# A change to a kernel

A Trainium2 kernel in Tile for eight cores. Each change is traced through the code before it is run; then its result is given, and at the end why.

## The reference

~~~python
import numpy as np
import jax
import jax.numpy as jnp
def _softmax(x, axis=-1):
    return jax.nn.softmax(x, axis=axis)
def _gelu(x):
    return jax.nn.gelu(x, approximate=True)
def _silu(x):
    return jax.nn.silu(x)
def _sigmoid(x):
    return jax.nn.sigmoid(x)
def _layernorm(x, axis=-1, eps=1e-05):
    m = jnp.mean(x, axis=axis, keepdims=True)
    v = jnp.var(x, axis=axis, keepdims=True)
    return (x - m) / jnp.sqrt(v + eps)
def _scatter_add(tgt, idx, src, axis=0):
    return tgt.at[idx].add(src)
def _segment_sum(src, seg, n):
    return jax.ops.segment_sum(src, seg, n)
kernel_name = 'mk_macaron_d1_jaxref_r8_aeec90'
def setup_float32(seed: int=0):
    np.random.seed(seed)
    _w = jnp.asarray
    def _L0_attn_setup():
        import jax, jax.numpy as jnp
        import numpy as np
        B, L, D, P = (4, 512, 128, 32)
        EPS = 1e-08
        def _feature_map(x):
            return jax.nn.elu(x) + 1.0
        key = jax.random.key(0)
        kx, kq, kk, kv, kp = jax.random.split(key, 5)
        x = jax.random.normal(kx, (B, L, D), dtype=jnp.float32)
        scale = 1.0 / np.sqrt(D)
        Wq = jax.random.uniform(kq, (D, D), jnp.float32, -scale, scale)
        Wk = jax.random.uniform(kk, (D, D), jnp.float32, -scale, scale)
        Wv = jax.random.uniform(kv, (D, D), jnp.float32, -scale, scale)
        g = jax.random.normal(kp, (D, P), dtype=jnp.float32)
        proj, _ = jnp.linalg.qr(g, mode='reduced')
        return {'x': x, 'Wq': Wq, 'Wk': Wk, 'Wv': Wv, 'proj': proj}
    _L0_attn_in = _L0_attn_setup()
    def _L0_ffn_setup():
        import jax, jax.numpy as jnp
        import numpy as np
        D_MODEL = 128
        D_FF = 512
        N_EXPERTS = 4
        key = jax.random.key(0)
        ks = jax.random.split(key, 8)
        s_in = 1.0 / np.sqrt(D_MODEL)
        s_ff = 1.0 / np.sqrt(D_FF)
        x = jax.random.normal(ks[0], (4, 256, D_MODEL), dtype=jnp.float32)
        W1 = jax.random.uniform(ks[1], (N_EXPERTS, D_MODEL, D_FF), jnp.float32, -s_in, s_in)
        b1 = jax.random.uniform(ks[2], (N_EXPERTS, D_FF), jnp.float32, -s_in, s_in)
        W2 = jax.random.uniform(ks[3], (N_EXPERTS, D_FF, D_MODEL), jnp.float32, -s_ff, s_ff)
        b2 = jax.random.uniform(ks[4], (N_EXPERTS, D_MODEL), jnp.float32, -s_ff, s_ff)
        Wg = jax.random.uniform(ks[5], (D_MODEL, N_EXPERTS), jnp.float32, -s_in, s_in)
        bg = jax.random.uniform(ks[6], (N_EXPERTS,), jnp.float32, -s_in, s_in)
        return {'x': x, 'W1': W1, 'b1': b1, 'W2': W2, 'b2': b2, 'Wg': Wg, 'bg': bg}
    _L0_ffn_in = _L0_ffn_setup()
    _d = {'L0_attn_x': _L0_attn_in['x'], 'L0_attn_Wq': _L0_attn_in['Wq'], 'L0_attn_Wk': _L0_attn_in['Wk'], 'L0_attn_Wv': _L0_attn_in['Wv'], 'L0_attn_proj': _L0_attn_in['proj'], 'L0_ffn_W1': _L0_ffn_in['W1'], 'L0_ffn_b1': _L0_ffn_in['b1'], 'L0_ffn_W2': _L0_ffn_in['W2'], 'L0_ffn_b2': _L0_ffn_in['b2'], 'L0_ffn_Wg': _L0_ffn_in['Wg'], 'L0_ffn_bg': _L0_ffn_in['bg']}
    _x0 = _d['L0_attn_x']
    _d['L0_attn_x'] = jax.random.normal(jax.random.fold_in(jax.random.key(0), 1), (2, 2048, 128), dtype=_x0.dtype)
    del _x0
    return _d
def reference_float32(L0_attn_x, L0_attn_Wq, L0_attn_Wk, L0_attn_Wv, L0_attn_proj, L0_ffn_W1, L0_ffn_b1, L0_ffn_W2, L0_ffn_b2, L0_ffn_Wg, L0_ffn_bg):
    def _L0_attn_ref(x, Wq, Wk, Wv, proj):
        import jax, jax.numpy as jnp
        import numpy as np
        B, L, D, P = (4, 512, 128, 32)
        EPS = 1e-08
        def _feature_map(x):
            return jax.nn.elu(x) + 1.0
        q = jnp.einsum('bld,ed->ble', x, Wq)
        k = jnp.einsum('bld,ed->ble', x, Wk)
        v = jnp.einsum('bld,ed->ble', x, Wv)
        q_prime = _feature_map(q @ proj)
        k_prime = _feature_map(k @ proj)
        kv = jnp.einsum('blp,bld->bpd', k_prime, v)
        num = jnp.einsum('blp,bpd->bld', q_prime, kv)
        z = 1.0 / (jnp.sum(q_prime, axis=-1, keepdims=True) + EPS)
        return num * z
    def _L0_ffn_ref(x, W1, b1, W2, b2, Wg, bg):
        import jax, jax.numpy as jnp
        import numpy as np
        D_MODEL = 128
        D_FF = 512
        N_EXPERTS = 4
        gate_logits = jnp.einsum('bld,de->ble', x, Wg) + bg
        idx = jnp.argmax(jax.nn.softmax(gate_logits, axis=-1), axis=-1)
        h = jnp.einsum('bld,edf->belf', x, W1) + b1[None, :, None, :]
        h = jax.nn.gelu(h, approximate=False)
        y = jnp.einsum('belf,efd->beld', h, W2) + b2[None, :, None, :]
        onehot = jax.nn.one_hot(idx, N_EXPERTS, dtype=x.dtype)
        out = jnp.einsum('beld,ble->bld', y, onehot)
        return out
    x = L0_attn_x
    x = x + 0.5 * _L0_ffn_ref(_layernorm(x, axis=-1), L0_ffn_W1, L0_ffn_b1, L0_ffn_W2, L0_ffn_b2, L0_ffn_Wg, L0_ffn_bg)
    x = x + _L0_attn_ref(_layernorm(x, axis=-1), L0_attn_Wq, L0_attn_Wk, L0_attn_Wv, L0_attn_proj)
    x = x + 0.5 * _L0_ffn_ref(_layernorm(x, axis=-1), L0_ffn_W1, L0_ffn_b1, L0_ffn_W2, L0_ffn_b2, L0_ffn_Wg, L0_ffn_bg)
    return x
_drawn_inputs = setup_float32
def setup_float32(seed=0):
    import zlib
    import numpy as np
    out = dict(_drawn_inputs(seed))
    spreads = {}
    factors = {}
    for name, (base, spread) in spreads.items():
        noise = np.random.default_rng([zlib.crc32(name.encode()), seed]).standard_normal(out[name].shape)
        drawn = base * np.exp(spread * noise) if base else spread * noise
        out[name] = jnp.asarray(drawn.astype(out[name].dtype))
    for name, factor in factors.items():
        out[name] = (out[name] * factor).astype(out[name].dtype)
    return out
def setup_inputs():
    return {k: jnp.asarray(v).astype(jnp.bfloat16) for k, v in setup_float32(0).items()}
def reference(**inputs):
    out = reference_float32(**{k: v.astype(jnp.float32) for k, v in inputs.items()})
    return jax.tree.map(lambda v: v.astype(jnp.bfloat16), out)
~~~

## The kernel

This version passes the check below.

~~~python
import numpy as np
import ml_dtypes
from concourse import bass, mybir
BF = mybir.dt.bfloat16
F32 = mybir.dt.float32
ALU = mybir.AluOpType
ACT = mybir.ActivationFunctionType
AX = mybir.AxisListType
PS = bass.MemoryType.PSUM
def input_shard_spec():
    return {"L0_attn_x": (None, ("core_a", "core_b", "hbm"), None)}
def _tables():
    ident = np.eye(128, dtype=np.float32)
    cen = np.eye(128, dtype=np.float32)
    cen[127, :] = -1.0
    cen[:, 127] = 0.0
    return np.concatenate([ident, cen], axis=1).astype(ml_dtypes.bfloat16)
def kernel(tc, ins, outs):
    nc = tc.nc
    out = outs[0]
    V, S, G, T = nc.vector, nc.scalar, nc.gpsimd, nc.tensor
    groups = [list(range(8))]
    with (
        tc.tile_pool(name="const", bufs=1) as cp,
        tc.tile_pool(name="work", bufs=2) as wp,
        tc.tile_pool(name="ps_y", bufs=1, space=PS) as py,
    ):
        ybank = [py.tile([128, 512], F32, name=f"ybank{i}") for i in range(2)]
        mbank = [py.tile([128, 512], F32, name=f"mbank{i}") for i in range(2)]
        hb = [py.tile([128, 1024], F32, name=f"hb{i}") for i in range(2)]
        ctr = {"y": 0, "m": 0, "h": 0, "c": 0}
        def hslot(n):
            ctr["h"] += 1
            return hb[ctr["h"] % 2][:, 0:n]
        def cslot():
            ctr["c"] += 1
            return (hb[0], hb[1], mbank[0], mbank[1])[ctr["c"] % 4][:, 0:512]
        def pmt(dt=F32):
            h = mbank[ctr["m"] % 2]
            ctr["m"] += 1
            return h[:] if dt == F32 else h[:].bitcast(BF)
        def yt():
            ctr["y"] += 1
            return ybank[ctr["y"] % 2][:, 0:256].rearrange("p (c d) -> p c d", c=2)
        tab_d = nc.inline_tensor(_tables(), name="tables")
        xin = cp.tile([128, 2, 2, 128], BF, name="xin")
        nc.sync.dma_start(out=xin[:, 0], in_=ins["L0_attn_x"][0].rearrange("(p c) d -> p c d", c=2))
        tab = cp.tile([128, 256], BF, name="tab")
        nc.sync.dma_start(out=tab[:], in_=tab_d[:, :])
        ident, cen = tab[:, 0:128], tab[:, 128:256]
        w1 = [cp.tile([128, 2, 512], BF, name=f"w1_{i}") for i in range(2)]
        w1p = cp.tile([128, 4, 512], BF, name="w1p")
        nc.sync.dma_start(out=w1[0][:], in_=ins["L0_ffn_W1"][0:2].rearrange("e d f -> d e f"))
        nc.sync.dma_start(out=w1[1][:], in_=ins["L0_ffn_W1"][2:4].rearrange("e d f -> d e f"))
        wsrc = cp.tile([128, 512], BF, name="wsrc")
        V.memset(wsrc[:], 0.0)
        actw = cp.tile([128, 8], F32, name="actw")
        S.activation(actw[:], wsrc[:, 0:8], ACT.Gelu)
        wgh = cp.tile([128, 2, 4], BF, name="wgh")
        V.memset(wgh[:], 0.0)
        xnT = [cp.tile([128, 256], BF, name=f"xnT{i}") for i in range(2)]
        for i in range(2):
            V.memset(xnT[i][:], 1.0)
        row0 = cp.tile([128, 128], BF, name="row0")
        V.memset(row0[:], 0.0)
        V.memset(row0[0:1], 1.0)
        b2r = cp.tile([128, 4, 128], BF, name="b2r")
        V.memset(b2r[:], 0.0)
        G.dma_start(out=xin[:, 1], in_=ins["L0_attn_x"][1].rearrange("(c p) d -> p c d", c=2))
        G.dma_start(out=w1p[127:128], in_=ins["L0_ffn_b1"][:, :].unsqueeze(0))
        wg = cp.tile([128, 4], BF, name="wg")
        nc.sync.dma_start(out=wg[:], in_=ins["L0_ffn_Wg"][:, :])
        nc.sync.dma_start(out=wgh[127:128, 0, :], in_=ins["L0_ffn_bg"][:].unsqueeze(0))
        w2 = [cp.tile([128, 2, 4, 128], BF, name=f"w2_{i}") for i in range(2)]
        nc.sync.dma_start(out=w2[0][:], in_=ins["L0_ffn_W2"][0:2].rearrange("e (p c) d -> p e c d", c=4))
        nc.sync.dma_start(out=b2r[0:1], in_=ins["L0_ffn_b2"][:, :].unsqueeze(0))
        nc.sync.dma_start(out=w2[1][:], in_=ins["L0_ffn_W2"][2:4].rearrange("e (p c) d -> p e c d", c=4))
        proj = cp.tile([128, 32], BF, name="proj")
        nc.sync.dma_start(out=proj[:], in_=ins["L0_attn_proj"][:, :])
        wqkv = cp.tile([128, 3, 128], BF, name="wqkv")
        for i, nm in enumerate(("Wk", "Wq", "Wv")):
            nc.sync.dma_start(out=wqkv[:, i], in_=ins["L0_attn_" + nm][:, :])
        mhalf = cp.tile([128, 2], F32, name="mhalf")
        G.memset(mhalf[:], -0.5)
        kfp = [cp.tile([128, 2, 128], BF, name=f"kfp{i}") for i in range(2)]
        for i in range(2):
            V.memset(kfp[i][:], 0.0)
        def warm(n, cols=512):
            p = hslot(512)
            for _ in range(n):
                T.matmul(p[:, 0:cols], lhsT=wsrc[:, 0:128], rhs=wsrc[:, 0:cols], start=True, stop=True)
        def stats1(x):
            st = wp.tile([128, 2, 6], F32, name="st")
            for c in range(2):
                V.bn_stats(st[:, c], x[:, c])
            return st
        def stats2(st):
            mv = wp.tile([128, 2, 2], F32, name="mv")
            for c in range(2):
                V.bn_aggr(mv[:, c], st[:, c])
            ve = wp.tile([128, 2], F32, name="ve")
            G.tensor_scalar(ve[:], mv[:, :, 1], 1e-5, None, ALU.add)
            rs = wp.tile([128, 2], F32, name="rs")
            G.tensor_tensor(rs[:], ve[:], mhalf[:], ALU.pow)
            return mv, rs
        def stats(x):
            return stats2(stats1(x))
        def apply(x, mv, rs):
            xn = wp.tile([128, 2, 128], BF, name="xn")
            for c in range(2):
                V.tensor_scalar(xn[:, c], x[:, c], mv[:, c, 0:1], rs[:, c : c + 1], ALU.subtract, ALU.mult)
            return xn
        def transposed(xn):
            pt = pmt(BF)
            for c in range(2):
                T.transpose(pt[:, c * 128 : (c + 1) * 128], xn[:, c], ident)
            return pt[:, 0:256]
        def evac_xnT(b, pt):
            V.tensor_copy(xnT[b][0:127], pt[0:127])
        gs = {}
        def W1(b, e, defer=False):
            hp = hslot(1024)
            for fc in range(4):
                T.matmul(hp[:, fc * 256 : (fc + 1) * 256], lhsT=w1p[:, e, fc::4], rhs=xnT[b][:], start=True, stop=True)
            g = wp.tile([128, 4, 256], BF, name=f"g{e}")
            def act():
                S.activation(g[:].rearrange("p a b -> p (a b)"), hp, ACT.Gelu)
            gs[b, e] = g
            if defer:
                return act
            act()
        def gate(b):
            xT = xnT[b]
            lg = pmt()
            for c in range(2):
                for k in range(2):
                    T.matmul(lg[:, c * 4 : c * 4 + 4], lhsT=xT[:, c * 128 : (c + 1) * 128], rhs=wgh[:, k], start=(k == 0), stop=(k == 1))
            lv = lg[:, 0:8].rearrange("p (c e) -> p c e", c=2)
            mx = wp.tile([128, 2], F32, name="mx")
            V.tensor_reduce(mx[:], lv, AX.X, ALU.max)
            m1 = wp.tile([128, 2, 4], F32, name="m1")
            V.tensor_tensor(m1[:], lv, mx[:].unsqueeze(2).broadcast_to([128, 2, 4]), ALU.is_ge)
            n = wp.tile([128, 2, 2], F32, name="n")
            G.tensor_scalar(n[:], m1[:, :, 1:3], -1.0, 1.0, ALU.mult, ALU.add)
            P = wp.tile([128, 2, 4], F32, name="P")
            G.memset(P[:, :, 0:1], 0.5)
            G.tensor_scalar(P[:, :, 1:2], m1[:, :, 0:1], -0.5, 0.5, ALU.mult, ALU.add)
            G.tensor_tensor(P[:, :, 2:3], P[:, :, 1:2], n[:, :, 0:1], ALU.mult)
            G.tensor_tensor(P[:, :, 3:4], P[:, :, 2:3], n[:, :, 1:2], ALU.mult)
            m = wp.tile([128, 2, 4], F32, name="m")
            G.tensor_tensor(m[:], m1[:], P[:], ALU.mult)
            return m
        def W2(b, e):
            yp = yt()
            g = gs[b, e]
            T.matmul(yp, lhsT=row0[:], rhs=b2r[:, e].unsqueeze(1).broadcast_to([128, 2, 128]), start=True, stop=False, skip_group_check=True)
            for c in range(2):
                for fc in range(4):
                    T.matmul(
                        yp[:, c],
                        lhsT=g[:, fc, c * 128 : (c + 1) * 128],
                        rhs=w2[e // 2][:, e % 2, fc],
                        start=False,
                        stop=(c == 1 and fc == 3),
                        skip_group_check=True,
                    )
            return yp
        def comb1(yp, e, m, acc, y, c):
            V.scalar_tensor_tensor(y[:, c], yp[:, c], m[:, c, e : e + 1], acc[:, c], ALU.mult, ALU.add)
        def comb(yp, e, m, acc, y):
            for c in range(2):
                comb1(yp, e, m, acc, y, c)
        def subm(x, mv, act):
            xc = wp.tile([128, 2, 128], BF, name="xc")
            for c in range(2):
                if act:
                    S.activation(xc[:, c], x[:, c], ACT.Identity, bias=mv[:, c, 0:1], scale=-1.0)
                else:
                    V.tensor_scalar(xc[:, c], x[:, c], mv[:, c, 0:1], -1.0, ALU.subtract, ALU.mult)
            return xc
        def qkv(pt, act):
            xT = wp.tile([128, 256], BF, name="xTa")
            if act:
                S.copy(xT[:], pt)
            else:
                V.tensor_copy(xT[:], pt)
            pp = pmt()
            kq = pp[:, 0:128].rearrange("p (s c k) -> p s c k", s=2, c=2)
            for c in range(2):
                T.matmul(kq[:, :, c, :], lhsT=xT[:, c * 128 : (c + 1) * 128], rhs=wall[:, 0:64].rearrange("p (s k) -> p s k", s=2), start=True, stop=True)
            vp = pmt()
            for c in range(2):
                T.matmul(vp[:, c * 128 : 128 + c * 128], lhsT=xT[:, c * 128 : (c + 1) * 128], rhs=wall[:, 64:192], start=True, stop=True)
            return pp, vp
        def feat_h(pp, rs, pool):
            hs = wp.tile([128, 2, 2, 32], F32, name="hs")
            V.tensor_tensor(
                hs[:],
                pp[:, 0:128].rearrange("p (s c k) -> p s c k", s=2, c=2),
                rs[:].unsqueeze(1).unsqueeze(3).broadcast_to([128, 2, 2, 32]),
                ALU.mult,
            )
            hf = hs[:].rearrange("p s c k -> p (s c k)")
            t = wp.tile([128, 128], F32, name="t")
            S.activation(t[:], hf, ACT.Tanh, scale=-0.5)
            rl = wp.tile([128, 2, 64], F32, name="rl")
            (G if pool else V).tensor_scalar(rl[:].rearrange("p s k -> p (s k)"), hf, 0.0, -1.0, ALU.max, ALU.add)
            return t, rl
        def feat_e(t):
            V.tensor_scalar(t[:], t[:], 0.0, 1.0, ALU.max, ALU.add)
            ek = wp.tile([128, 2, 64], F32, name="ek")
            V.reciprocal(ek[:, 0], t[:, 0:64])
            return ek
        def feat_x(ek, t):
            V.reciprocal(ek[:, 1], t[:, 64:128])
        def feat_k(b, ek, rl):
            V.scalar_tensor_tensor(
                kfp[b][:, :, 0:32],
                ek[:, 0].rearrange("p (c k) -> p c k", c=2), 2.0,
                rl[:, 0].rearrange("p (c k) -> p c k", c=2), ALU.mult, ALU.add,
            )
        def vals(vp, rs, act):
            v = wp.tile([128, 2, 128], BF, name="v")
            if act:
                for c in range(2):
                    S.mul(v[:, c], vp[:, c * 128 : 128 + c * 128], rs[:, c : c + 1])
            else:
                V.tensor_tensor(
                    v[:],
                    vp[:, 0:256].rearrange("p (c d) -> p c d", c=2),
                    rs[:].unsqueeze(2).broadcast_to([128, 2, 128]),
                    ALU.mult,
                )
            return v
        def kvmm(b, v):
            kv = pmt()
            for c in range(2):
                T.matmul(kv[:, 0:128], lhsT=kfp[b][:, c], rhs=v[:, c], start=(c == 0), stop=(c == 1))
            return kv
        def kvsend(b, kv, act):
            kvs = wp.tile([32, 128], BF, name="kvs")
            if act:
                S.copy(kvs[:], kv[0:32, 0:128])
            else:
                V.tensor_copy(kvs[:], kv[0:32, 0:128])
            inc = cc.remote_dma_broadcast_einops(every[b][:], kvs[:], remote_sem=cc.sems[b], repeat="R (h p) f -> S (R p) h f", sizes={"h": 2})
            cc.wait_inc(cc.sems[b], inc, acquire=[every[b][:]])
        def qfeat(ek, rl):
            qf = wp.tile([128, 4, 16], BF, name="qf")
            V.scalar_tensor_tensor(qf[:].rearrange("p a k -> p (a k)"), ek[:, 1], 2.0, rl[:, 1], ALU.mult, ALU.add)
            return qf
        def qrep(qf):
            qr = wp.tile([128, 4, 8, 16], BF, name="qr")
            V.tensor_copy(qr[:], qf[:].unsqueeze(2).broadcast_to([128, 4, 8, 16]))
            return qr
        def zsum(qf):
            z = wp.tile([128, 2], F32, name="z")
            V.tensor_reduce(z[:], qf[:].rearrange("p (c h) k -> p c (h k)", c=2), AX.X, ALU.add)
            return z
        def zeps(z):
            V.tensor_scalar(z[:], z[:], 1e-8, None, ALU.add)
        def zrec(z):
            V.reciprocal(z[:], z[:])
        def qtrans(qz, act):
            qT = wp.tile([128, 4, 128], BF, name="qT")
            pt = pmt(BF)
            for c in range(2):
                for h in range(2):
                    i = 2 * c + h
                    T.transpose(
                        pt[:, i * 128 : i * 128 + 128],
                        qz[:, i].rearrange("p r k -> p (r k)"),
                        ident,
                    )
            if act:
                S.copy(qT[:].rearrange("p a b -> p (a b)"), pt[:, 0:512])
            else:
                V.tensor_copy(qT[:].rearrange("p a b -> p (a b)"), pt[:, 0:512])
            return qT
        def attn_num(b, qT):
            nm = pmt()
            for c in range(2):
                for h in range(2):
                    T.matmul(nm[:, c * 128 : c * 128 + 128], lhsT=qT[:, 2 * c + h], rhs=every[b][:, h], start=(h == 0), stop=(h == 1))
            return nm[:, 0:256]
        def attn_add(nm, z, x, y, c):
            V.scalar_tensor_tensor(y[:, c], nm[:, c * 128 : (c + 1) * 128], z[:, c : c + 1], x[:, c], ALU.mult, ALU.add)
        def send_out(b):
            inc = cc.remote_dma_broadcast_einops(gat[:], x3[b][:].rearrange("p c d -> p (c d)"), remote_sem=cc.sems[2], repeat="R p f -> S p R f")
            cc.wait_inc(cc.sems[2], inc, acquire=[gat[:]])
            nc.sync.dma_start(out=out[b].rearrange("(r p c) d -> p r (c d)", r=8, c=2), in_=gat[:])
        def send_chunk(c):
            inc = cc.remote_dma_broadcast_einops(gac[c][:], x3[1][:, c], remote_sem=cc.sems[3 + c], repeat="R (p two) f -> S p R (two f)", sizes={"two": 2})
            cc.wait_inc(cc.sems[3 + c], inc, acquire=[gac[c][:]])
            nc.sync.dma_start(out=out[1].rearrange("(r c q two) d -> c q r (two d)", r=8, c=2, two=2)[c], in_=gac[c][:])
        def stats_c(x, c):
            st = wp.tile([128, 6], F32, name="stc")
            V.bn_stats(st[:], x[:, c])
            mv = wp.tile([128, 2], F32, name="mvc")
            V.bn_aggr(mv[:], st[:])
            ve = wp.tile([128, 1], F32, name="vec")
            G.tensor_scalar(ve[:], mv[:, 1:2], 1e-5, None, ALU.add)
            rs = wp.tile([128, 1], F32, name="rsc")
            G.tensor_tensor(rs[:], ve[:], mhalf[:, 0:1], ALU.pow)
            return mv, rs
        def apply_c(x, c, mv, rs):
            xn = wp.tile([128, 128], BF, name="xnc")
            V.tensor_scalar(xn[:], x[:, c], mv[:, 0:1], rs[:], ALU.subtract, ALU.mult)
            return xn
        def trans_c(xn, c):
            pt = pmt(BF)[:, 0:128]
            T.transpose(pt, xn[:], ident)
            return pt
        def evac_c(pt, c):
            V.tensor_copy(xnT[1][0:127, c * 128 : (c + 1) * 128], pt[0:127])
        def gate_c(c):
            lg = pmt()
            for k in range(2):
                T.matmul(lg[:, 0:4], lhsT=xnT[1][:, c * 128 : (c + 1) * 128], rhs=wgh[:, k], start=(k == 0), stop=(k == 1))
            mx = wp.tile([128, 1], F32, name="mxc")
            V.tensor_reduce(mx[:], lg[:, 0:4], AX.X, ALU.max)
            m1 = wp.tile([128, 4], F32, name="m1c")
            V.tensor_tensor(m1[:], lg[:, 0:4], mx[:].broadcast_to([128, 4]), ALU.is_ge)
            n = wp.tile([128, 2], F32, name="nc")
            G.tensor_scalar(n[:], m1[:, 1:3], -1.0, 1.0, ALU.mult, ALU.add)
            P = wp.tile([128, 4], F32, name="Pc")
            G.memset(P[:, 0:1], 0.5)
            G.tensor_scalar(P[:, 1:2], m1[:, 0:1], -0.5, 0.5, ALU.mult, ALU.add)
            G.tensor_tensor(P[:, 2:3], P[:, 1:2], n[:, 0:1], ALU.mult)
            G.tensor_tensor(P[:, 3:4], P[:, 2:3], n[:, 1:2], ALU.mult)
            m = wp.tile([128, 4], F32, name="mc")
            G.tensor_tensor(m[:], m1[:], P[:], ALU.mult)
            return m
        def W1c(e, c):
            hp = cslot()
            for fc in range(4):
                T.matmul(hp[:, fc * 128 : (fc + 1) * 128], lhsT=w1p[:, e, fc::4], rhs=xnT[1][:, c * 128 : (c + 1) * 128], start=True, stop=True)
            g = wp.tile([128, 4, 128], BF, name=f"gc{e}")
            S.activation(g[:].rearrange("p a b -> p (a b)"), hp, ACT.Gelu)
            gs[1, e, c] = g
        def W2c(e, c):
            ctr["y"] += 1
            yp = ybank[ctr["y"] % 2][:, 0:128]
            T.matmul(yp, lhsT=row0[:], rhs=b2r[:, e], start=True, stop=False)
            for fc in range(4):
                T.matmul(yp, lhsT=gs[1, e, c][:, fc], rhs=w2[e // 2][:, e % 2, fc], start=False, stop=(fc == 3))
            return yp
        def combc(yp, e, m, c, y):
            V.scalar_tensor_tensor(y[:, c], yp, m[:, e : e + 1], x2[1][:, c], ALU.mult, ALU.add)
        x1 = [cp.tile([128, 2, 128], F32, name=f"x1_{b}") for b in range(2)]
        x2 = [cp.tile([128, 2, 128], F32, name=f"x2_{b}") for b in range(2)]
        x3 = [cp.tile([128, 2, 128], BF, name=f"x3_{b}") for b in range(2)]
        every = [cp.tile([128, 2, 128], BF, name=f"every{b}") for b in range(2)]
        gat = cp.tile([128, 8, 256], BF, name="gat")
        gac = [cp.tile([64, 8, 256], BF, name=f"gac{c}") for c in range(2)]
        wall = cp.tile([128, 192], BF, name="wall")
        def center(e, pw):
            T.matmul(pw, lhsT=cen, rhs=w1[e // 2][:, e % 2], start=True, stop=True)
        def fill(n):
            warm(n)
        def body():
            warm(6)
            mv0, rs0 = stats(xin[:, 0])
            for e in range(2):
                pw = hslot(512)
                center(e, pw)
                S.copy(w1p[0:127, e], pw[0:127])
            xn0 = apply(xin[:, 0], mv0, rs0)
            pt0 = transposed(xn0)
            center(2, ybank[0][:])
            S.copy(w1p[0:127, 2], ybank[0][0:127])
            pg = pmt()
            T.matmul(pg[:, 0:4], lhsT=cen, rhs=wg[:], start=True, stop=True)
            evac_xnT(0, pt0)
            W1(0, 0)
            V.tensor_copy(wgh[0:127, 0], pg[0:127, 0:4])
            V.tensor_tensor(wgh[0:127, 1], pg[0:127, 0:4], wgh[0:127, 0], ALU.subtract)
            W1(0, 1)
            mv1, rs1 = stats(xin[:, 1])
            center(3, ybank[1][:])
            V.tensor_copy(w1p[0:127, 3], ybank[1][0:127])
            m0 = gate(0)
            W1(0, 2)
            y0 = W2(0, 0)
            xn1 = apply(xin[:, 1], mv1, rs1)
            pt1 = transposed(xn1)
            W1(0, 3)
            evac_xnT(1, pt1)
            pq = pmt()
            for i in range(2):
                T.matmul(pq[:, i * 32 : i * 32 + 32], lhsT=wqkv[:, i], rhs=proj[:], start=True, stop=True)
            comb(y0, 0, m0, xin[:, 0], x1[0])
            y1 = W2(0, 1)
            m1 = gate(1)
            V.tensor_scalar(wall[:, 0:64], pq[:, 0:64], -1.0, None, ALU.mult)
            W1(1, 0)
            comb(y1, 1, m0, x1[0], x1[0])
            y2 = W2(0, 2)
            pv = pmt(BF)
            T.transpose(pv[:, 0:128], wqkv[:, 2], ident)
            V.tensor_scalar(wall[:, 64:192], pv[:, 0:128], -1.0, None, ALU.mult)
            comb(y2, 2, m0, x1[0], x1[0])
            y3 = W2(0, 3)
            W1(1, 1)
            comb(y3, 3, m0, x1[0], x1[0])
            mv, rsA = stats(x1[0])
            xc = subm(x1[0], mv, False)
            y0 = W2(1, 0)
            W1(1, 2)
            pt = transposed(xc)
            comb1(y0, 0, m1, xin[:, 1], x1[1], 0)
            y1 = W2(1, 1)
            pp, vp = qkv(pt, False)
            g13 = W1(1, 3, True)
            comb1(y0, 0, m1, xin[:, 1], x1[1], 1)
            hA = feat_h(pp, rsA, True)
            g13()
            v = vals(vp, rsA, False)
            comb1(y1, 1, m1, x1[1], x1[1], 0)
            ek = feat_e(hA[0])
            rl = hA[1]
            y2 = W2(1, 2)
            feat_k(0, ek, rl)
            kv = kvmm(0, v)
            comb1(y1, 1, m1, x1[1], x1[1], 1)
            feat_x(ek, hA[0])
            kvsend(0, kv, True)
            y3 = W2(1, 3)
            qf = qfeat(ek, rl)
            qr = qrep(qf)
            comb(y2, 2, m1, x1[1], x1[1])
            qT0 = qtrans(qr, True)
            z0 = zsum(qf)
            comb(y3, 3, m1, x1[1], x1[1])
            zeps(z0)
            st1 = stats1(x1[1])
            zrec(z0)
            fill(3)
            mv, rsB = stats2(st1)
            xc = subm(x1[1], mv, True)
            nm = attn_num(0, qT0)
            attn_add(nm, z0, x1[0], x2[0], 0)
            attn_add(nm, z0, x1[0], x2[0], 1)
            pt = transposed(xc)
            stC = stats1(x2[0])
            mvC, rsC = stats2(stC)
            fill(2)
            pp, vp = qkv(pt, True)
            hB = feat_h(pp, rsB, True)
            v = vals(vp, rsB, True)
            fill(3)
            ek = feat_e(hB[0])
            rl = hB[1]
            feat_k(1, ek, rl)
            kv = kvmm(1, v)
            xn = apply(x2[0], mvC, rsC)
            pt = transposed(xn)
            kvsend(1, kv, True)
            evac_xnT(0, pt)
            W1(0, 0)
            m0 = gate(0)
            feat_x(ek, hB[0])
            qf = qfeat(ek, rl)
            qr = qrep(qf)
            W1(0, 1)
            qT1 = qtrans(qr, False)
            z1 = zsum(qf)
            zeps(z1)
            zrec(z1)
            y = W2(0, 0)
            nm = attn_num(1, qT1)
            W1(0, 2)
            attn_add(nm, z1, x1[1], x2[1], 0)
            mva, rsa = stats_c(x2[1], 0)
            attn_add(nm, z1, x1[1], x2[1], 1)
            mvb, rsb = stats_c(x2[1], 1)
            comb(y, 0, m0, x2[0], x2[0])
            y = W2(0, 1)
            xn = apply_c(x2[1], 0, mva, rsa)
            W1(0, 3)
            pta = trans_c(xn, 0)
            evac_c(pta, 0)
            comb(y, 1, m0, x2[0], x2[0])
            xn = apply_c(x2[1], 1, mvb, rsb)
            y = W2(0, 2)
            ptb = trans_c(xn, 1)
            evac_c(ptb, 1)
            W1c(0, 0)
            comb(y, 2, m0, x2[0], x2[0])
            ma = gate_c(0)
            W1c(1, 0)
            mb = gate_c(1)
            y = W2(0, 3)
            comb(y, 3, m0, x2[0], x3[0])
            send_out(0)
            W1c(2, 0)
            seq = [(0, 0), (1, 0), (2, 0), (3, 0), (0, 1), (1, 1), (2, 1), (3, 1)]
            for i, (e, c) in enumerate(seq):
                if i + 3 < len(seq):
                    W1c(*seq[i + 3])
                yp = W2c(e, c)
                combc(yp, e, (ma, mb)[c], c, x3[1] if e == 3 else x2[1])
                if (e, c) == (3, 0):
                    send_chunk(0)
            send_chunk(1)
        E = mybir.EngineType
        shared = [t[:] for t in (*every, gat, *gac)]
        with (
            tc.manual_schedule(engines={E.PE, E.DVE, E.Activation, E.Pool}),
            tc.collective(replica_groups=groups, shared_outs=shared, sems=5) as cc,
        ):
            body()
~~~

## The check

Each version is built for the chip and then run in the instruction-level simulator with its race detector on. The run must end, and the outputs must be finite and agree with the reference within bounds. A version can fail by a data race, a semaphore race, a deadlock, NaN or inf, wrong values, a read of memory that it has not written, or a refusal by the build. The simulator fills memory that was never written with NaN and refuses most reads of bytes that still belong to an earlier tile. Tile gives a tile its slot at its first write; tiles of one tag take their slots in the order in which the code first writes them, while other ready work may be reordered; a deadlock over slots is found when the kernel is built.

## Change 1, to the kernel above

~~~diff
--- before.py
+++ after.py
@@ -45,6 +45,7 @@
         tab_d = nc.inline_tensor(_tables(), name="tables")
         xin = cp.tile([128, 2, 2, 128], BF, name="xin")
         nc.sync.dma_start(out=xin[:, 0], in_=ins["L0_attn_x"][0].rearrange("(p c) d -> p c d", c=2))
+        nc.sync.dma_start(out=xin[:, 1], in_=ins["L0_attn_x"][1].rearrange("(c p) d -> p c d", c=2))
         tab = cp.tile([128, 256], BF, name="tab")
         nc.sync.dma_start(out=tab[:], in_=tab_d[:, :])
         ident, cen = tab[:, 0:128], tab[:, 128:256]
@@ -66,7 +67,6 @@
         V.memset(row0[0:1], 1.0)
         b2r = cp.tile([128, 4, 128], BF, name="b2r")
         V.memset(b2r[:], 0.0)
-        G.dma_start(out=xin[:, 1], in_=ins["L0_attn_x"][1].rearrange("(c p) d -> p c d", c=2))
         G.dma_start(out=w1p[127:128], in_=ins["L0_ffn_b1"][:, :].unsqueeze(0))
         wg = cp.tile([128, 4], BF, name="wg")
         nc.sync.dma_start(out=wg[:], in_=ins["L0_ffn_Wg"][:, :])
@@ -74,6 +74,8 @@
         w2 = [cp.tile([128, 2, 4, 128], BF, name=f"w2_{i}") for i in range(2)]
         nc.sync.dma_start(out=w2[0][:], in_=ins["L0_ffn_W2"][0:2].rearrange("e (p c) d -> p e c d", c=4))
         nc.sync.dma_start(out=b2r[0:1], in_=ins["L0_ffn_b2"][:, :].unsqueeze(0))
+        b2c = cp.tile([4, 128], BF, name="b2c")
+        nc.sync.dma_start(out=b2c[:], in_=ins["L0_ffn_b2"][:, :])
         nc.sync.dma_start(out=w2[1][:], in_=ins["L0_ffn_W2"][2:4].rearrange("e (p c) d -> p e c d", c=4))
         proj = cp.tile([128, 32], BF, name="proj")
         nc.sync.dma_start(out=proj[:], in_=ins["L0_attn_proj"][:, :])
@@ -82,6 +84,11 @@
             nc.sync.dma_start(out=wqkv[:, i], in_=ins["L0_attn_" + nm][:, :])
         mhalf = cp.tile([128, 2], F32, name="mhalf")
         G.memset(mhalf[:], -0.5)
+        Pt = cp.tile([128, 4, 4], F32, name="Pt")
+        G.memset(Pt[:, 0:2, 0:1], 0.5)
+        G.memset(Pt[:, 2:4, 0:1], 1.0)
+        xm = [cp.tile([128, 2, 256], BF, name=f"xm{i}") for i in range(2)]
+        mT = cp.tile([4, 256], BF, name="mT")
         kfp = [cp.tile([128, 2, 128], BF, name=f"kfp{i}") for i in range(2)]
         for i in range(2):
             V.memset(kfp[i][:], 0.0)
@@ -118,10 +125,10 @@
         def evac_xnT(b, pt):
             V.tensor_copy(xnT[b][0:127], pt[0:127])
         gs = {}
-        def W1(b, e, defer=False):
+        def W1(b, e, defer=False, src=None):
             hp = hslot(1024)
             for fc in range(4):
-                T.matmul(hp[:, fc * 256 : (fc + 1) * 256], lhsT=w1p[:, e, fc::4], rhs=xnT[b][:], start=True, stop=True)
+                T.matmul(hp[:, fc * 256 : (fc + 1) * 256], lhsT=w1p[:, e, fc::4], rhs=xnT[b][:] if src is None else src, start=True, stop=True)
             g = wp.tile([128, 4, 256], BF, name=f"g{e}")
             def act():
                 S.activation(g[:].rearrange("p a b -> p (a b)"), hp, ACT.Gelu)
@@ -150,6 +157,54 @@
             m = wp.tile([128, 2, 4], F32, name="m")
             G.tensor_tensor(m[:], m1[:], P[:], ALU.mult)
             return m
+        def gate01():
+            lg = pmt()
+            for i in range(4):
+                for k in range(2):
+                    T.matmul(lg[:, i * 4 : i * 4 + 4], lhsT=xnT[i // 2][:, (i % 2) * 128 : (i % 2 + 1) * 128], rhs=wgh[:, k], start=(k == 0), stop=(k == 1))
+            lv = lg[:, 0:16].rearrange("p (c e) -> p c e", c=4)
+            mx = wp.tile([128, 4], F32, name="mx4")
+            V.tensor_reduce(mx[:], lv, AX.X, ALU.max)
+            m1 = wp.tile([128, 4, 4], F32, name="m14")
+            V.tensor_tensor(m1[:], lv, mx[:].unsqueeze(2).broadcast_to([128, 4, 4]), ALU.is_ge)
+            n = wp.tile([128, 4, 3], F32, name="n4")
+            G.tensor_scalar(n[:], m1[:, :, 0:3], -1.0, 1.0, ALU.mult, ALU.add)
+            for e in range(3):
+                G.tensor_tensor(Pt[:, :, e + 1 : e + 2], Pt[:, :, e : e + 1], n[:, :, e : e + 1], ALU.mult)
+            m = wp.tile([128, 2, 4], F32, name="m")
+            G.tensor_tensor(m[:], m1[:, 0:2], Pt[:, 0:2], ALU.mult)
+            mb = wp.tile([128, 2, 4], BF, name="mb")
+            G.tensor_tensor(mb[:], m1[:, 2:4], Pt[:, 2:4], ALU.mult)
+            return m, mb
+        def maskrep(mb, i):
+            mr = pmt()
+            for e in range(2):
+                for c in range(2):
+                    o = e * 256 + c * 128
+                    T.matmul(mr[:, o : o + 128], lhsT=mb[:, c, 2 * i + e : 2 * i + e + 1].broadcast_to([128, 128]), rhs=ident, start=True, stop=True)
+            return mr
+        def xmask(mr, i):
+            V.tensor_tensor(xm[i][:], mr.rearrange("p (e t) -> p e t", e=2), xnT[1][:].unsqueeze(1).broadcast_to([128, 2, 256]), ALU.mult)
+        def maskT(mb):
+            pt = pmt()
+            for c in range(2):
+                T.matmul(pt[0:4, c * 128 : c * 128 + 128], lhsT=mb[:, c, :], rhs=ident, start=True, stop=True)
+            return pt
+        def bias_m(yp):
+            for c in range(2):
+                T.matmul(yp[:, c], lhsT=mT[:, c * 128 : (c + 1) * 128], rhs=b2c[:], start=True, stop=False, skip_group_check=True)
+        def W2m(yp, e):
+            g = gs[1, e]
+            for c in range(2):
+                for fc in range(4):
+                    T.matmul(
+                        yp[:, c],
+                        lhsT=g[:, fc, c * 128 : (c + 1) * 128],
+                        rhs=w2[e // 2][:, e % 2, fc],
+                        start=False,
+                        stop=(e == 3 and fc == 3),
+                        skip_group_check=True,
+                    )
         def W2(b, e):
             yp = yt()
             g = gs[b, e]
@@ -192,7 +247,7 @@
             for c in range(2):
                 T.matmul(vp[:, c * 128 : 128 + c * 128], lhsT=xT[:, c * 128 : (c + 1) * 128], rhs=wall[:, 64:192], start=True, stop=True)
             return pp, vp
-        def feat_h(pp, rs, pool):
+        def feat_h(pp, rs, ex):
             hs = wp.tile([128, 2, 2, 32], F32, name="hs")
             V.tensor_tensor(
                 hs[:],
@@ -201,10 +256,15 @@
                 ALU.mult,
             )
             hf = hs[:].rearrange("p s c k -> p (s c k)")
+            rl = wp.tile([128, 2, 64], F32, name="rl")
+            if ex:
+                ek = wp.tile([128, 2, 64], F32, name="ek")
+                S.activation(ek[:].rearrange("p s k -> p (s k)"), hf, ACT.Exp)
+                G.tensor_scalar(rl[:].rearrange("p s k -> p (s k)"), hf, 0.0, None, ALU.max)
+                return ek, rl
             t = wp.tile([128, 128], F32, name="t")
             S.activation(t[:], hf, ACT.Tanh, scale=-0.5)
-            rl = wp.tile([128, 2, 64], F32, name="rl")
-            (G if pool else V).tensor_scalar(rl[:].rearrange("p s k -> p (s k)"), hf, 0.0, -1.0, ALU.max, ALU.add)
+            G.tensor_scalar(rl[:].rearrange("p s k -> p (s k)"), hf, 0.0, -1.0, ALU.max, ALU.add)
             return t, rl
         def feat_e(t):
             V.tensor_scalar(t[:], t[:], 0.0, 1.0, ALU.max, ALU.add)
@@ -216,8 +276,8 @@
         def feat_k(b, ek, rl):
             V.scalar_tensor_tensor(
                 kfp[b][:, :, 0:32],
-                ek[:, 0].rearrange("p (c k) -> p c k", c=2), 2.0,
-                rl[:, 0].rearrange("p (c k) -> p c k", c=2), ALU.mult, ALU.add,
+                ek[:, 0].rearrange("p (c k) -> p c k", c=2), 1.0 if b else 2.0,
+                rl[:, 0].rearrange("p (c k) -> p c k", c=2), ALU.min if b else ALU.mult, ALU.add,
             )
         def vals(vp, rs, act):
             v = wp.tile([128, 2, 128], BF, name="v")
@@ -245,9 +305,9 @@
                 V.tensor_copy(kvs[:], kv[0:32, 0:128])
             inc = cc.remote_dma_broadcast_einops(every[b][:], kvs[:], remote_sem=cc.sems[b], repeat="R (h p) f -> S (R p) h f", sizes={"h": 2})
             cc.wait_inc(cc.sems[b], inc, acquire=[every[b][:]])
-        def qfeat(ek, rl):
+        def qfeat(b, ek, rl):
             qf = wp.tile([128, 4, 16], BF, name="qf")
-            V.scalar_tensor_tensor(qf[:].rearrange("p a k -> p (a k)"), ek[:, 1], 2.0, rl[:, 1], ALU.mult, ALU.add)
+            V.scalar_tensor_tensor(qf[:].rearrange("p a k -> p (a k)"), ek[:, 1], 1.0 if b else 2.0, rl[:, 1], ALU.min if b else ALU.mult, ALU.add)
             return qf
         def qrep(qf):
             qr = wp.tile([128, 4, 8, 16], BF, name="qr")
@@ -347,6 +407,8 @@
             return yp
         def combc(yp, e, m, c, y):
             V.scalar_tensor_tensor(y[:, c], yp, m[:, e : e + 1], x2[1][:, c], ALU.mult, ALU.add)
+        def preload(fn):
+            S.activation(actw[:], wsrc[:, 0:8], fn)
         x1 = [cp.tile([128, 2, 128], F32, name=f"x1_{b}") for b in range(2)]
         x2 = [cp.tile([128, 2, 128], F32, name=f"x2_{b}") for b in range(2)]
         x3 = [cp.tile([128, 2, 128], BF, name=f"x3_{b}") for b in range(2)]
@@ -361,112 +423,118 @@
         def body():
             warm(6)
             mv0, rs0 = stats(xin[:, 0])
-            for e in range(2):
-                pw = hslot(512)
-                center(e, pw)
-                S.copy(w1p[0:127, e], pw[0:127])
+            mv1, rs1 = stats(xin[:, 1])
+            pw = hslot(512)
+            center(0, pw)
+            S.copy(w1p[0:127, 0], pw[0:127])
             xn0 = apply(xin[:, 0], mv0, rs0)
             pt0 = transposed(xn0)
+            evac_xnT(0, pt0)
+            pw = hslot(512)
+            center(1, pw)
+            S.copy(w1p[0:127, 1], pw[0:127])
             center(2, ybank[0][:])
             S.copy(w1p[0:127, 2], ybank[0][0:127])
             pg = pmt()
             T.matmul(pg[:, 0:4], lhsT=cen, rhs=wg[:], start=True, stop=True)
-            evac_xnT(0, pt0)
             W1(0, 0)
             V.tensor_copy(wgh[0:127, 0], pg[0:127, 0:4])
             V.tensor_tensor(wgh[0:127, 1], pg[0:127, 0:4], wgh[0:127, 0], ALU.subtract)
+            xn1 = apply(xin[:, 1], mv1, rs1)
             W1(0, 1)
-            mv1, rs1 = stats(xin[:, 1])
+            pt1 = transposed(xn1)
+            evac_xnT(1, pt1)
             center(3, ybank[1][:])
+            m0, mb = gate01()
             V.tensor_copy(w1p[0:127, 3], ybank[1][0:127])
-            m0 = gate(0)
             W1(0, 2)
             y0 = W2(0, 0)
-            xn1 = apply(xin[:, 1], mv1, rs1)
-            pt1 = transposed(xn1)
             W1(0, 3)
-            evac_xnT(1, pt1)
             pq = pmt()
             for i in range(2):
                 T.matmul(pq[:, i * 32 : i * 32 + 32], lhsT=wqkv[:, i], rhs=proj[:], start=True, stop=True)
+            V.tensor_scalar(wall[:, 0:64], pq[:, 0:64], -1.0, None, ALU.mult)
             comb(y0, 0, m0, xin[:, 0], x1[0])
+            mr = maskrep(mb, 0)
+            xmask(mr, 0)
             y1 = W2(0, 1)
-            m1 = gate(1)
-            V.tensor_scalar(wall[:, 0:64], pq[:, 0:64], -1.0, None, ALU.mult)
-            W1(1, 0)
+            mr = maskrep(mb, 1)
             comb(y1, 1, m0, x1[0], x1[0])
+            W1(1, 0, src=xm[0][:, 0])
             y2 = W2(0, 2)
+            xmask(mr, 1)
+            pm = maskT(mb)
+            comb(y2, 2, m0, x1[0], x1[0])
+            y3 = W2(0, 3)
+            V.tensor_copy(mT[:], pm[0:4, 0:256])
+            W1(1, 1, src=xm[0][:, 1])
+            comb(y3, 3, m0, x1[0], x1[0])
+            mv, rsA = stats(x1[0])
             pv = pmt(BF)
             T.transpose(pv[:, 0:128], wqkv[:, 2], ident)
+            xc = subm(x1[0], mv, False)
             V.tensor_scalar(wall[:, 64:192], pv[:, 0:128], -1.0, None, ALU.mult)
-            comb(y2, 2, m0, x1[0], x1[0])
-            y3 = W2(0, 3)
-            W1(1, 1)
-            comb(y3, 3, m0, x1[0], x1[0])
-            mv, rsA = stats(x1[0])
-            xc = subm(x1[0], mv, False)
-            y0 = W2(1, 0)
-            W1(1, 2)
+            yb = yt()
+            bias_m(yb)
+            W2m(yb, 0)
+            W1(1, 2, src=xm[1][:, 0])
             pt = transposed(xc)
-            comb1(y0, 0, m1, xin[:, 1], x1[1], 0)
-            y1 = W2(1, 1)
+            W2m(yb, 1)
             pp, vp = qkv(pt, False)
-            g13 = W1(1, 3, True)
-            comb1(y0, 0, m1, xin[:, 1], x1[1], 1)
-            hA = feat_h(pp, rsA, True)
+            g13 = W1(1, 3, True, src=xm[1][:, 1])
+            hA = feat_h(pp, rsA, False)
             g13()
             v = vals(vp, rsA, False)
-            comb1(y1, 1, m1, x1[1], x1[1], 0)
             ek = feat_e(hA[0])
             rl = hA[1]
-            y2 = W2(1, 2)
+            W2m(yb, 2)
             feat_k(0, ek, rl)
+            feat_x(ek, hA[0])
             kv = kvmm(0, v)
-            comb1(y1, 1, m1, x1[1], x1[1], 1)
-            feat_x(ek, hA[0])
             kvsend(0, kv, True)
-            y3 = W2(1, 3)
-            qf = qfeat(ek, rl)
+            preload(ACT.Exp)
+            W2m(yb, 3)
+            qf = qfeat(0, ek, rl)
+            for c in range(2):
+                V.scalar_tensor_tensor(x1[1][:, c], yb[:, c], 0.5, xin[:, 1, c], ALU.mult, ALU.add)
             qr = qrep(qf)
-            comb(y2, 2, m1, x1[1], x1[1])
+            st1 = stats1(x1[1])
             qT0 = qtrans(qr, True)
+            mv, rsB = stats2(st1)
+            xc = subm(x1[1], mv, True)
             z0 = zsum(qf)
-            comb(y3, 3, m1, x1[1], x1[1])
             zeps(z0)
-            st1 = stats1(x1[1])
             zrec(z0)
             fill(3)
-            mv, rsB = stats2(st1)
-            xc = subm(x1[1], mv, True)
+            pt = transposed(xc)
+            fill(1)
+            pp, vp = qkv(pt, True)
+            hB = feat_h(pp, rsB, True)
             nm = attn_num(0, qT0)
             attn_add(nm, z0, x1[0], x2[0], 0)
             attn_add(nm, z0, x1[0], x2[0], 1)
-            pt = transposed(xc)
+            v = vals(vp, rsB, True)
+            preload(ACT.Gelu)
+            fill(2)
+            ek, rl = hB
+            feat_k(1, ek, rl)
             stC = stats1(x2[0])
             mvC, rsC = stats2(stC)
+            kv = kvmm(1, v)
+            kvsend(1, kv, True)
+            qf = qfeat(1, ek, rl)
+            qr = qrep(qf)
             fill(2)
-            pp, vp = qkv(pt, True)
-            hB = feat_h(pp, rsB, True)
-            v = vals(vp, rsB, True)
-            fill(3)
-            ek = feat_e(hB[0])
-            rl = hB[1]
-            feat_k(1, ek, rl)
-            kv = kvmm(1, v)
             xn = apply(x2[0], mvC, rsC)
+            qT1 = qtrans(qr, True)
             pt = transposed(xn)
-            kvsend(1, kv, True)
             evac_xnT(0, pt)
             W1(0, 0)
             m0 = gate(0)
-            feat_x(ek, hB[0])
-            qf = qfeat(ek, rl)
-            qr = qrep(qf)
-            W1(0, 1)
-            qT1 = qtrans(qr, False)
             z1 = zsum(qf)
             zeps(z1)
             zrec(z1)
+            W1(0, 1)
             y = W2(0, 0)
             nm = attn_num(1, qT1)
             W1(0, 2)
~~~

### Trace

1. The hunks in order.
   - The load of `xin[:, 1]` moves from the Pool queue to the sync queue.
   - `b2c` [4,128] is added and loaded from `L0_ffn_b2`.
   - `Pt` [128,4,4], `xm` (two of [128,2,256] BF) and `mT` [4,256] are added; `Pt` column 0 gets memsets of 0.5 and 1.0.
   - `W1` gains `src`.
   - New functions: `gate01`, `maskrep`, `xmask`, `maskT` (mbank slots), `bias_m` and `W2m` (ybank).
   - `feat_h`, `feat_k` and `qfeat` gain an Exp form for batch 1.
   - `preload` writes `actw`.
   - `body` is reordered: batch 1's first FFN masks its input and sums four experts in one PSUM tile `yb`.

2. Load and constants. `xin[:, 1]` keeps its source view, "(c p) d -> p c d", and its destination, so only the queue changes. `b2c` is filled by one DMA with expert on the partition, 4 rows of 128. `Pt` columns 1 to 3 are written in `gate01` at `Pt[:, :, e + 1 : e + 2]` for e = 0, 1, 2, each reading column e, which is already written. Every byte of `Pt` has a writer before `m` and `mb` read it.

3. `gate01`. Is the first maximum chosen? With m1 = (0,1,1,0), n = (1,0,0), so a row starting at 1.0 gives Pt = (1,1,0,0) and the product is (0,1,0,0). For rows 0:2 the start is 0.5, as the old `P` had. Pool operands `m1`, `n`, `Pt` are all in SBUF; the PSUM logits are read only by Vector. In the logits loop each i finishes its k = 0, 1 pair before the next i opens with `start=True`, so no open sum loses its bits there. This closes.

4. `maskrep` and `xmask`. The stationary operand is one column of `mb` broadcast to 128 columns, against `ident`, so out[m, t] = mb[t]. Offsets are 0, 128, 256, 384, a full bank of 512 fp32. Each matmul is complete alone, and a later `start=True` clears bits rather than data. `xmask` multiplies by `xnT[1]`, ones row 127 included, so a masked token gives h = 0 and Gelu(0) = 0. One operand is in PSUM and one in SBUF, which Vector may take. The masked scheme is right algebraically: the sum over experts leaves the chosen one.

5. mbank rotation. Calls run `pq`, mr0, mr1, `pm`, `pv`. mr1 reuses `pq`'s bank, after `V.tensor_scalar(wall[:, 0:64], pq[:, 0:64], ...)`. `pm` reuses mr0's bank after `xmask(mr, 0)`. `pv` reuses mr1's after `xmask(mr, 1)`. Later, `nm` reuses `pp`'s bank after `feat_h` has read it, and `kv` reuses `vp`'s after `vals`. No reader is traced after the overwrite.

6. ybank rotation. y0 takes ybank[1], after the copy of `center(3, ...)`. y1 takes 0, y2 takes 1 after `comb(y0...)`, y3 takes 0 after `comb(y1...)`, `yb` takes 1 after `comb(y2...)`. Slots are sound.

7. The sum in `yb`. `yt()` returns `ybank[...][:, 0:256]` as [128, c=2, 128]: fp32 columns 0–127 for c = 0 and 128–255 for c = 1, one 2 KiB bank. `bias_m` runs
   `T.matmul(yp[:, c], lhsT=mT[:, c * 128 : (c + 1) * 128], rhs=b2c[:], start=True, stop=False, ...)` for c = 0 and then c = 1.
   Does the c = 0 bias survive? By hand:
   - c = 0: start clears the bank's bits, writes the bias to columns 0–127, sets their bits.
   - c = 1: the output covers all 128 partitions, thus all four quadrants. The Trainium skill's PSUM page states that a starting matmul clears the written-bits of the whole 2 KiB bank on the quadrants touched, leaving the data. Columns 0–127 lose their bits; 128–255 are written with bits set.
   - `W2m(yb, 0)`, c = 0, fc = 0: `start=False` on columns 0–127 whose bits are clear. The same page says such a matmul overwrites. The bias is replaced by the first product.
   - fc = 1..3 then add. c = 1, fc = 0 finds its bits set and adds to its bias.
   - Middle, e = 1, and last, e = 3: all bits are set, everything accumulates.
   So `yb[:, 0]` holds the expert outputs without b2, and `yb[:, 1]` is complete. `skip_group_check=True` on all of these silences a group check. The old `W2` started both halves with one broadcast matmul and avoided this.

8. Can order rescue it? All are TensorE instructions in one body, and the PSUM writes land in issue order by that page. Both bias matmuls precede `W2m(yb, 0)` on one engine in traced order. The loss occurs on every run and on each of the eight cores.

9. Size. b2 is uniform within 1/sqrt(128) = 0.088, rms 0.051; the residual loses half, about 0.026 rms, against x of spread 1. Is that hidden by bf16? The missing term is the same vector for all tokens of one expert, over half of batch 1's 2048 tokens. Through Wv (gain about 0.58) each value shifts by about 0.015, or about 0.007 after averaging four experts. Attention sums 1024 such tokens without dividing by length, with k features near 1.1: a shift near 8 per element. The random part of the sum is near sqrt(2048) × 0.58 × 1.2, about 31. The relative error in all of batch 1's attention output is thus roughly a fifth, and it reaches the output through x2. This is far above bf16 rounding, although the check's bound is not printed.

10. Remaining places. Exp form: min(exp(h), 1) + max(h, 0) equals elu(h) + 1 for both signs; batch 0 keeps 2/(1+tanh form). Both `ek` tiles share a tag and shape, two slots, two uses. `preload` writes only `actw`. `g13()` fires before any other `hslot` call. `mT` and `b2c` both start at partition 0 with K = 4. `mb` is rebound later by `gate_c(1)`, after its last use as a mask. Growth is under 4 KiB a partition. All inputs of the added instructions have writers.

11. Weighing. The one fault is certain on every schedule: the second `start=True` in `bias_m` discards the first half's bias. The bytes are written and finite, accesses are ordered, and the slots are free in time, so no race, unwritten read or hang is expected ahead of it. The forecast is finite but wrong values in batch 1; the residual doubt is the unseen tolerance.

Verdict before the run: it gives wrong values (chance of passing: 7 in 100).

### Result

The version gave wrong values.

~~~text
AssertionError: relative error 7.199943e-02 > 2e-2
assert 0.07199943469878262 < 0.02
~~~

## Trying a fix

Step 7 already found this fault. The relative error of 7.199943e-02 against 2e-2 is finite wrong output, as the b2 lost from `yb[:, 0]` would give. The repair must let `bias_m` start only once in the bank; `start=(c == 0)` does so without another matmul.

~~~diff
--- before.py
+++ after.py
@@ -193,5 +193,5 @@
         def bias_m(yp):
             for c in range(2):
-                T.matmul(yp[:, c], lhsT=mT[:, c * 128 : (c + 1) * 128], rhs=b2c[:], start=True, stop=False, skip_group_check=True)
+                T.matmul(yp[:, c], lhsT=mT[:, c * 128 : (c + 1) * 128], rhs=b2c[:], start=(c == 0), stop=False, skip_group_check=True)
         def W2m(yp, e):
             g = gs[1, e]
~~~

The first bias matmul clears the bank's bits and writes columns 0-127. The second finds the bits of columns 128-255 clear, so it overwrites them and leaves the first half's bits set; every `W2m` product then adds. The new dependence is on issue order within TensorE, which the traced order gives. No slot or byte count changes. The remaining risk is a smaller numerical fault in the masked gate or the Exp form. Chance of passing: 91 in 100.

The patched version passed the check.

The pass confirms that `start=(c == 0)` cures the fault, since no other line changed between the two runs; the patched version was not run on a chip. It adds no instruction or wait, gives up no part of the change, and leaves `bias_m` as two matmuls. The numerical doubt that the forecast kept about the masks and the Exp form did not show. In the printed code every other sum ends before another `start=True` reaches its bank.

## Why change 1 failed

The deciding rule is the one that step 7 takes from the Trainium skill's PSUM page: a starting matmul clears the written-bits of its whole bank on the quadrants it touches, not the data. The original kernel was protected because `W2` started both halves with one broadcast matmul, `lhsT=row0[:]`. The page reports the rule as measured on trn2 silicon, so a chip would give wrong numbers too, without an error; not run there.

The trace in hindsight. Step 7 decided it by running c = 0 and c = 1 by hand against the bank-wide clear; step 8 closed the escape through order, since TensorE's PSUM writes land in issue order. Step 9's own figures, 8 against 31, give about a quarter rather than its "roughly a fifth". It rested on an estimate with an unprinted bound: the result settles that the bound is 2e-2 and that the loss exceeds it. The run does not isolate batch 1's attention output, so that estimate stays unmeasured. The patched version keeps the masks, the Exp form and the bank rotation, so the closings of steps 3 to 6 and 10 are borne out in the simulator.

To carry over. While a sum in a PSUM bank still has products to add, check that no other matmul into that bank and those quadrants has `start=True`, whichever columns it writes. A change that turns one starting matmul into several is one way to break this. A `skip_group_check=True` there is a reason to trace the written-bits by hand.
